# A change to a kernel

A Trainium2 kernel in raw Bass. Each change is traced through the code before it is run; then its result is given, and at the end why.

## The inputs

From the reference program:

~~~python
kernel_name = 'mk_adj_preln_d2_adj_r2_c40eba'
_drawn_inputs = setup_inputs
def setup_inputs(seed: int=0):
    np.random.seed(seed)
    _w = jnp.asarray
    def _rec_inputs():
        import jax
        import jax.numpy as jnp
        _gk = jax.random.key(seed)
        x = -0.0002037 + 1 * jax.random.normal(jax.random.fold_in(_gk, 1), (5000, 128), jnp.float32)
        _a = jax.random.bernoulli(jax.random.fold_in(_gk, 2), 0.0032, (5000, 5000))
        _af = _a.astype(jnp.float32)
        adj = _af
        return (x, adj)
    x, adj = _rec_inputs()
    def _L0_gnn_setup():
        import jax, jax.numpy as jnp
        import numpy as np
        N = 5000
        F = 128
        C = 16
        AL = 0.1
        EPS = 1e-12
        key = jax.random.key(seed)
        k1, k2, k3, k4 = jax.random.split(key, 4)
        A = (jax.random.uniform(k1, (N, N)) > 0.99).astype(jnp.float32)
        x = jax.random.normal(k2, (N, F), dtype=jnp.float32)
        h0 = jax.random.normal(k3, (N, F), dtype=jnp.float32)
        labels = jax.random.randint(k4, (N,), 0, C)
        y = jax.nn.one_hot(labels, C, dtype=jnp.float32)
        return {'input': x, 'A': A, 'h0': h0, 'y': y}
    _L0_gnn_all = _L0_gnn_setup()
    _L0_gnn_in = {k: v for k, v in _L0_gnn_all.items() if k in ('h0', 'y')}
    del _L0_gnn_all
    def _L1_gnn_setup():
        import jax, jax.numpy as jnp
        import numpy as np
        N = 4096
        D = 128
        ALPHA = 0.2
        NEG_INF = -9000000000000000.0
        key = jax.random.key(seed)
        k1, k2, k3, k4, k5, k6 = jax.random.split(key, 6)
        inputs = jax.random.normal(k1, (N, D), dtype=jnp.float32)
        adj = (jax.random.uniform(k2, (N, N)) < 32.0 / N).astype(jnp.float32)
        adj = jnp.maximum(adj, jnp.eye(N, dtype=jnp.float32))
        cmt_weight = jax.random.uniform(k3, (N, 1), dtype=jnp.float32)
        W = jax.random.normal(k4, (D, D), dtype=jnp.float32) * (1.0 / np.sqrt(D))
        a1 = jax.random.normal(k5, (D, 1), dtype=jnp.float32) * 0.1
        a2 = jax.random.normal(k6, (D, 1), dtype=jnp.float32) * 0.1
        return {'inputs': inputs, 'adj': adj, 'cmt_weight': cmt_weight, 'W': W, 'a1': a1, 'a2': a2}
    _L1_gnn_all = _L1_gnn_setup()
    _L1_gnn_in = {k: v for k, v in _L1_gnn_all.items() if k in ('cmt_weight', 'W', 'a1', 'a2')}
    del _L1_gnn_all
    return {'x': x, 'adj': adj, 'L0_gnn_h0': _L0_gnn_in['h0'], 'L0_gnn_y': _L0_gnn_in['y'], 'L1_gnn_cmt_weight': _L1_gnn_in['cmt_weight'], 'L1_gnn_W': _L1_gnn_in['W'], 'L1_gnn_a1': _L1_gnn_in['a1'], 'L1_gnn_a2': _L1_gnn_in['a2']}
def setup_inputs(seed=0):
    import zlib
    import numpy as np
    out = dict(_drawn_inputs(seed))
    spreads = {}
    factors = {'L1_gnn_a1': 3.676}
    for name, (base, spread) in spreads.items():
        noise = np.random.default_rng([zlib.crc32(name.encode()), seed]).standard_normal(out[name].shape)
        drawn = base * np.exp(spread * noise) if base else spread * noise
        out[name] = jnp.asarray(drawn.astype(out[name].dtype))
    for name, factor in factors.items():
        out[name] = (out[name] * factor).astype(out[name].dtype)
    return out
~~~

## The kernel

This version passes the check below. Parts that the changes do not touch are left out, as marked.

~~~python
from contextlib import ExitStack
import concourse.bass as bass
from concourse import mybir
ALU = mybir.AluOpType
ACT = mybir.ActivationFunctionType
F32 = mybir.dt.float32
F16 = mybir.dt.float16
BF16 = mybir.dt.bfloat16
U8 = mybir.dt.uint8
AX = mybir.AxisListType
RMAX = bass.bass_isa.ReduceOp.max
P = 128
N = 5000
F = 128
C = 16
GROUPS = 10
GR = N // GROUPS
T = 4
ST = (GR - P) // (T - 1)
DUP = P - ST
NT = GROUPS * T
GW = T * P
HALF = GROUPS // 2
SLOTS = 5
EPS = 1e-5
L1_EPS = 1e-12
H_SCALE = 1024.0
B_SCALE = 16384.0
SLOPE = 0.2
MIX = 0.9
PAIRS = NT // 2
FIRST = 2 * T
EARLY = NT - T
EARLY_PAIRS = 2
TAIL = (range(0, T - 1), range(T - 1, T))
NEG_ACT = (5,9,13)
F1 = F + 1
TW = 2 * F1 + 1
HT_STEPS, WH_STEPS = (26, 28), (30, 32)
def graph_layers(nc, x, adj, h0, y, w, a1, a2, out, spill, f1_dram):
    with ExitStack() as ctx:
        def sb(name, shape, dt=F32):
            return ctx.enter_context(nc.sbuf_tensor(name, shape, dt))
        def sem(name):
            return ctx.enter_context(nc.semaphore(name))
# ... lines 46 to 60 left out
        def at(lo, n, dt=F32):
            v = arena[:, lo:lo + n]
            return v if dt == F32 else v.bitcast(dt)
        hm = at(0, NT * TW, F16).rearrange("p (k c) -> p k c", k=NT)
        wh = at(0, NT * TW).rearrange("p (k c) -> p k c", k=NT)[:, :, F1:TW]
        xm = hm[:, :, 0:4 * F1].rearrange("p k (m h c) -> p k m h c", m=2, h=2)
        yt = at(10360, 2560, F16)
        abuf = at(12920, 5000, BF16).rearrange("p (s t c) -> p s t c", s=SLOTS, t=T)
        gbuf = at(17920, 1024, F16).rearrange("p (s c) -> p s c", s=4)
        za = at(18944, 1024).rearrange("p (s t c) -> p s t c", s=2, t=T)
        zb = za[:, 0]
        hT = at(19968, 512)
        h0buf = za[:, 1]
        early = mask[:, HALF - 1].rearrange("p k c -> p (k c)")[:, 0:4 * 1000].bitcast(F32)
        ystage = early[:, 0:NT * C].rearrange("p (k c) -> p k c", k=NT)
        wraw, wT, araw = early[:, 640:768], early[:, 768:896], early[:, 896:898]
        stats = stage[:, 0:NT * 6].rearrange("p (k c) -> p k c", k=NT)
        f1b = at(10360, HALF * GW)
        vbuf = at(12920, 2048, BF16).rearrange("p (s j c) -> p s j c", s=4, j=2)
        mpos = at(14968, 2048, BF16).rearrange("p (s j c) -> p s j c", s=4, j=2)
        mneg = at(17016, 2048, BF16).rearrange("p (s j c) -> p s j c", s=4, j=2)
        raw = [v.rearrange("p (t h c) -> p t h c", t=T, h=2)
               for v in (stage[:, :], at(19064, T * 2 * F1))]
        hsb = at(19064, P)
        f1t = [at(12408 + P * i, P) for i in range(2)]
        bcol, dcol, bwc, dwc, sc, ac, cc = (at(20096 + NT * i, NT) for i in range(7))
        mw = at(20416, P)
        pm, gm, sm, hs1 = at(20550, 2), at(20554, 2), at(20558, 8), at(20568, 1)
        f12 = at(20620, 2 * NT)
        f1c, f2c = f12[:, 0:NT], f12[:, NT:2 * NT]
        hsum, top, nf2 = at(20700, 3 * GROUPS), at(20730, 2 * GROUPS), at(20750, NT)
        sums_a = stage[:, 0:T * (F + F1)].rearrange("p (t c) -> p t c", t=T)
        num = raw[0][:, :, 0, :]
        zs = stage[:, :].rearrange("p (t m c) -> p t m c", t=T, m=2)
        ps = ctx.enter_context(nc.psum_tensor("ps", [P, 8, 512], F32))
        bT = [ps[:, b, :].bitcast(BF16)[:, 0:GW] for b in (0, 1)]
        bP = ps[:, 1, :]
        bY = [ps[:, b, :] for b in (2, 3)]
        acc_a = ps[:, 4:8, 0:F + F1]
        acc_b = ps[:, :, 0:2 * F1].rearrange("p (t m) c -> p t m c", m=2)
        x_in = [sem(f"x_in{g}") for g in range(GROUPS)]
        y_in, w_in = sem("y_in"), sem("w_in")
        const_set, ident_set, identb_set = sem("const_set"), sem("ident_set"), sem("identb_set")
        dve_step, pool_step = sem("dve_step"), sem("pool_step")
        yt_raw, yt_set = sem("yt_raw"), sem("yt_set")
        wT_raw, wT_set, wa_raw, wx_set = sem("wT_raw"), sem("wT_set"), sem("wa_raw"), sem("wx_set")
        stats_set, var_set, std_set = sem("stats_set"), sem("var_set"), sem("std_set")
        za_set, za_split, h_set = sem("za_set"), sem("za_split"), sem("h_set")
        h0_in, h0_added = sem("h0_in"), sem("h0_added")
        adj_in = [sem(f"adj_in{i}") for i in range(SLOTS)]
        blk_t, blk_y = sem("blk_t"), sem("blk_y")
        mask_set, g_set = sem("mask_set"), sem("g_set")
        group_done, staged_a, summed_a = sem("group_done"), sem("staged_a"), sem("summed_a")
        x1_set, spilled = sem("x1_set"), sem("spilled")
        var1_set, std1_set, zb_set = sem("var1_set"), sem("std1_set"), sem("zb_set")
        ht_raw, ht_set, wh_raw, wh_out = sem("ht_raw"), sem("ht_set"), sem("wh_raw"), sem("wh_out")
        hs_set, f1t_raw, f1t_set, f1_out, f1_in = (
            sem("hs_set"), sem("f1t_raw"), sem("f1t_set"), sem("f1_out"), sem("f1_in"))
        hsb_set, mean_raw, mw_set = sem("hsb_set"), sem("mean_raw"), sem("mw_set")
        pm_set, gm_set, sm_set, bd_set = sem("pm_set"), sem("gm_set"), sem("sm_set"), sem("bd_set")
        row_set, ac_set, bw_set = sem("row_set"), sem("ac_set"), sem("bw_set")
        zx_set, zx_hi, xm_set = sem("zx_set"), sem("zx_hi"), sem("xm_set")
        neg_step = sem("neg_step")
        reloaded, v_set = sem("reloaded"), sem("v_set")
        mp_set, mn_set, m_used = sem("mp_set"), sem("mn_set"), sem("m_used")
        tile_done, evac, fin = sem("tile_done"), sem("evac"), sem("fin")
        none_set, mean_in, rec_b = sem("none_set"), sem("mean_in"), sem("rec_b")
        relu_set, stage_free = sem("relu_set"), sem("stage_free")
        prep, top_set = sem("prep"), sem("top_set")
        out_ready, out_done = sem("out_ready"), sem("out_done")
        dve_turn, f12_set = sem("dve_turn"), sem("f12_set")
        def rows(src, row0, width, col0=0, ncols=None):
            v = src[bass.ds(row0, GR), :] if not isinstance(row0, int) else src[row0:row0 + GR, :]
            return bass.AP(tensor=v.tensor, offset=v.offset + col0,
                           ap=[[width, P], [ST * width, T], [1, ncols or width]])
        def of_turn(q):
            return (q + HALF) % GROUPS
        def dsn(i, n):
            return slice(i, i + n) if isinstance(i, int) else bass.ds(i, n)
        def one(v, i):
            return v[:, dsn(i, 1)].rearrange("p k c -> p (k c)")
        block = ctx.enter_context(nc.Block())
        @block.sync
        def _(sp):
            def load_f1(q):
                flat = f1_dram[of_turn(q) * T:(of_turn(q) + 1) * T, :]
                sp.dma_start(f1b[:, q % HALF * GW:(q % HALF + 1) * GW],
                             bass.AP(tensor=flat.tensor, offset=flat.offset, ap=[[0, P], [1, GW]])
                             ).then_inc(f1_in, 16)
            for g in range(GROUPS):
                sp.dma_start(xs[:, g * T:(g + 1) * T, :], rows(x, g * GR, F)).then_inc(x_in[g], 16)
            for g in range(GROUPS):
                if g:
                    sp.wait_ge(h0_added, g)
                else:
                    sp.wait_ge(h_set, GROUPS)
                sp.dma_start(h0buf, rows(h0, g * GR, F)).then_inc(h0_in, 16)
                if g < HALF:
                    sp.wait_ge(mask_set, (g + 1) * NT)
# ... lines 160 to 167 left out
                    sp.wait_ge(f1_in, q * 16)
                load_f1(q)
            sp.wait_ge(f1t_set, 2)
            sp.dma_start(f1_dram[EARLY:NT, :], f1t[1][0:NT - EARLY, :]).then_inc(f1_out, 16)
            sp.wait_ge(f1_out, 32)
            sp.wait_ge(f1_in, (HALF - 1) * 16)
            load_f1(HALF - 1)
            for q in range(GROUPS):
                if q < HALF:
                    sp.wait_ge(v_set, (q + 1) * PAIRS)
                    sp.dma_start(mask[:, q].rearrange("p k c -> p (k c)"), spill[q]).then_inc(reloaded, 16)
                    sp.wait_ge(f1_in, (q + HALF) * 16)
                    load_f1(q + HALF)
                    sp.wait_ge(reloaded, (q + 1) * 16)
                if q == HALF - 1:
                    done = range(HALF)
                elif q >= HALF:
                    done = (q,)
                else:
                    done = ()
                for d in done:
                    sp.wait_ge(out_ready, d + (len(TAIL) if d == GROUPS - 1 else 1))
                    g = (d + HALF) % GROUPS
                    o = out[g * GR:(g + 1) * GR, :]
                    sp.dma_start(bass.AP(tensor=o.tensor, offset=o.offset,
                                         ap=[[F, ST], [ST * F, T], [1, F]]),
                                 xs[0:ST, g * T:(g + 1) * T, :]).then_inc(out_done, 16)
                    sp.dma_start(out[g * GR + T * ST:(g + 1) * GR, :], xs[ST:P, g * T + T - 1, :]
                                 ).then_inc(out_done, 16)
            sp.wait_ge(out_done, 16 * 2 * GROUPS)
        @block.gpsimd
        def _(pool):
            nc.gpsimd.memset(ident[:], 0.0).then_inc(pool_step, 1)
            nc.gpsimd.memset(identb[:], 0.0).then_inc(pool_step, 1)
            nc.gpsimd.memset(const[:, 0:1], EPS).then_inc(const_set, 1)
            nc.gpsimd.memset(const[:, 1:2], -2.0).then_inc(const_set, 1)
            pool.wait_ge(pool_step, 2)
            for i, done in ((ident, ident_set), (identb, identb_set)):
                nc.gpsimd.affine_select(out=i[:], in_=i[:], compare_op=ALU.not_equal, fill=1.0,
                                        base=0, pattern=[[-1, P]], channel_multiplier=1).then_inc(done, 1)
            nc.gpsimd.memset(const[:, 3:4], 1.0).then_inc(const_set, 1)
            pool.wait_ge(x_in[4], 16)
            def load(g, i):
                pool.dma_start(abuf[:, i % SLOTS], rows(adj, g * GR, N, i * GR, GR)
                               ).then_inc(adj_in[i % SLOTS], 16)
            def add_parts(p):
                pool.wait_ge(staged_a, p * 2 + 2)
                nc.gpsimd.tensor_tensor(sums_a[:, :, 0:F], sums_a[:, :, 0:F], sums_a[:, :, F1:F + F1],
                                        ALU.add).then_inc(summed_a, 1)
            def low_h(c):
                pool.wait_ge(za_split, 2 * c + 2)
                hg = hm[:, c * T:(c + 1) * T]
                nc.gpsimd.tensor_tensor(hg[:, :, F1:F + F1], za[:, c % 2], hg[:, :, 0:F], ALU.subtract
                                        ).then_inc(h_set, 1)
            for i in range(SLOTS):
                load(0, i)
            low_h(0)
            for i in range(GROUPS):
                if i + 1 < GROUPS:
                    low_h(i + 1)
                pool.wait_ge(blk_t, (i + 1) * T)
                load(0 if i + SLOTS < GROUPS else 1, (i + SLOTS) % GROUPS)
            add_parts(0)
            with pool.Fori(1, GROUPS - 1) as g:
                for i in range(GROUPS):
                    pool.wait_ge(blk_t, g * NT + (i + 1) * T)
                    load(g if i + SLOTS < GROUPS else g + 1, (i + SLOTS) % GROUPS)
                add_parts(g)
            for i in range(SLOTS):
                pool.wait_ge(blk_t, (GROUPS - 1) * NT + (i + 1) * T)
                load(GROUPS - 1, i + SLOTS)
            add_parts(GROUPS - 1)
            for i in range(2):
                pool.wait_ge(pm_set, i + 1)
                nc.gpsimd.partition_all_reduce(gm[:, i:i + 1], pm[:, i:i + 1], P, RMAX).then_inc(gm_set, 1)
            pool.wait_ge(bw_set, 1)
            for c in range(GROUPS):
                if c:
                    pool.wait_ge(xm_set, c)
                nc.gpsimd.tensor_tensor(
                    zs[:, :, 1, :], wh[:, c * T:(c + 1) * T, 0:F1],
                    dwc[:, c * T:(c + 1) * T].unsqueeze(2).to_broadcast([P, T, F1]), ALU.mult
                    ).then_inc(zx_set, 1)
        @block.tensor
        def _(pe):
            pe.wait_ge(ident_set, 1)
            pe.wait_ge(y_in, 16 * T)
            for g in range(GROUPS):
                if g >= 2:
                    pe.wait_ge(yt_set, g - 1)
                for t in range(T):
                    last = nc.tensor.transpose(ps[0:C, g % 2, t * P:(t + 1) * P],
                                               ystage[:, g * T + t, :], ident[:])
                last.then_inc(yt_raw, 1)
            pe.wait_ge(w_in, 48)
            nc.tensor.transpose(ps[:, 4, 0:F], wraw, ident[:]).then_inc(wT_raw, 1)
            pe.wait_ge(wT_set, 1)
            nc.tensor.matmul(ps[:, 5, 0:2], wT, araw, start=True, stop=True).then_inc(wa_raw, 1)
            def fill(g, k, lead=False):
                i = k // T
                if k % T == 0:
                    pe.wait_ge(adj_in[i % SLOTS], g * (16 * GROUPS // SLOTS) + 16 * (i // SLOTS + 1))
                if not lead:
                    pe.wait_ge(mask_set, g * NT + (k - 1))
                for t in range(T):
                    c = ST * (k % T)
                    last = nc.tensor.transpose(bT[k % 2][:, t * P:(t + 1) * P],
                                               abuf[:, i % SLOTS, t, c:c + P], identb[:])
                last.then_inc(blk_t, 1)
            def labels(g, k):
                nc.tensor.matmul(bY[k % 2], yt[0:C, k * P:(k + 1) * P], yt[0:C, dsn(g * GW, GW)],
                                 start=True, stop=True).then_inc(blk_y, 1)
            def add(g, k, first):
                if first and k % T == 0:
                    pe.wait_ge(h_set, k // T + 1)
                pe.wait_ge(g_set, g * NT + (k + 1))
                for t in range(T):
                    if k == 0 and not first and t % 2 == 0:
                        pe.wait_ge(staged_a, g * 2 + (t // 2 - 1))
                    last = nc.tensor.matmul(acc_a[:, t, :], gbuf[:, k % 4, t * P:(t + 1) * P],
                                            hm[:, k, 0:F + F1], start=(k == 0), stop=(k == NT - 1))
                    if k == NT - 1 and t % 2:
                        last.then_inc(group_done, 1)
            def transpose_h(p, part, bank=bP):
                pe.wait_ge(zb_set, p + 1)
                for t in (2 * part, 2 * part + 1):
                    last = nc.tensor.transpose(bank[:, t * P:(t + 1) * P], zb[:, t, :], ident[:])
                last.then_inc(ht_raw, 1)
            def project(p, part, bank=bP):
                pe.wait_ge(ht_set, p * 2 + (part + 1))
                for i in range(2):
                    t = 2 * part + i
                    last = nc.tensor.matmul(bank[:, i * (F + 2):(i + 1) * (F + 2)], hT[:, t * P:(t + 1) * P],
                                            wx[:], start=True, stop=True)
                last.then_inc(wh_raw, 1)
            def group_a(g, first=False, final=False):
                for k in range(NT):
                    ahead = (g if k + 2 < NT else g + 1, (k + 2) % NT)
                    going = not (final and k + 2 >= NT)
                    if not first:
                        if k - 1 in HT_STEPS:
                            pe.wait_ge(ht_set, g * 2 + (HT_STEPS.index(k - 1) - 1))
                        if k - 1 in WH_STEPS:
                            pe.wait_ge(wh_out, g * 2 + (WH_STEPS.index(k - 1) - 1))
                    if going:
                        fill(*ahead)
                    if not first and k in (*HT_STEPS, *WH_STEPS):
                        pe.wait_ge(mask_set, g * NT + (k + 2))
                        if k in HT_STEPS:
                            transpose_h(g - 1, HT_STEPS.index(k))
                        else:
                            project(g - 1, WH_STEPS.index(k))
                    if k == 0 and not first:
                        pe.wait_ge(g_set, g * NT + (k + 1))
                        labels(*ahead)
                    add(g, k, first)
                    if going and (k or first):
                        labels(*ahead)
            pe.wait_ge(identb_set, 1)
            pe.wait_ge(yt_set, GROUPS)
            for k in range(2):
                fill(0, k, True)
                labels(0, k)
            group_a(0, first=True)
            with pe.Fori(1, GROUPS - 1) as g:
                group_a(g)
            group_a(GROUPS - 1, final=True)
            pe.wait_ge(f12_set, 1)
            nc.tensor.transpose(ps[0:EARLY, 2, 0:P], f12[:, 0:EARLY], ident[:]).then_inc(f1t_raw, 1)
            pe.wait_ge(mask_set, GROUPS * NT)
            transpose_h(GROUPS - 1, 0)
            transpose_h(GROUPS - 1, 1, ps[:, 0, :])
            pe.wait_ge(f1t_set, 1)
            for part in range(2):
                project(GROUPS - 1, part, bY[part])
            pe.wait_ge(f12_set, 2)
            nc.tensor.transpose(ps[0:NT - EARLY, 0, 0:P], f1c[:, EARLY:NT], ident[:]).then_inc(f1t_raw, 1)
            pe.wait_ge(f1t_set, 2)
            pe.wait_ge(staged_a, GROUPS * 2)
            def mean_wh():
                pe.wait_ge(hsb_set, 1)
                nc.tensor.matmul(ps[:, 2, 0:F], hsb, wx[:, 0:F], start=True, stop=True).then_inc(mean_raw, 1)
                pe.wait_ge(mw_set, 1)
            mean_wh()
            def turn(q, first=False):
                for p in range(PAIRS):
                    if first and p % 2 == 0:
                        pe.wait_ge(xm_set, p // 2 + 1)
                    pe.wait_ge(mp_set, q * PAIRS + (p + 1))
                    pe.wait_ge(mn_set, q * PAIRS + (p + 1))
                    for t in range(T):
                        if p == 0 and not first:
                            pe.wait_ge(evac, q * T + (t + 1 - T))
                        for j in range(2):
                            k = 2 * p + j
                            for m, src in enumerate((mpos, mneg)):
                                last = nc.tensor.matmul(
                                    acc_b[:, t, m, :], src[:, p % 4, j, t * P:(t + 1) * P],
                                    xm[:, k, m].rearrange("p h c -> p (h c)"),
                                    start=(k == 0), stop=(k == NT - 1))
                        if p == PAIRS - 1:
                            last.then_inc(tile_done, 1)
                    if p < PAIRS - 1:
                        last.then_inc(m_used, 1)
                    else:
                        pe.wait_ge(tile_done, q * T + T)
                        pe.sem_inc(m_used, 1)
            turn(0, first=True)
            with pe.Fori(1, GROUPS) as q:
                turn(q)
        @block.scalar
        def _(act):
            for t in range(T):
                act.dma_start(ystage.rearrange("p (g t) c -> p g t c", t=T)[:, :, t, :],
                              bass.AP(tensor=y.tensor, offset=y.offset + t * ST * C,
                                      ap=[[C, P], [GR * C, GROUPS], [1, C]])).then_inc(y_in, 16)
            act.dma_start(wraw, w).then_inc(w_in, 16)
            act.dma_start(araw[:, 0:1], a1).then_inc(w_in, 16)
            act.dma_start(araw[:, 1:2], a2).then_inc(w_in, 16)
            def deviation_0(i, lo, hi):
                act.wait_ge(var_set, i + 1)
                nc.scalar.activation(inv[:, lo:hi], mv[:, lo:hi, 1], ACT.Sqrt, bias=const[:, 0:1]
                                     ).then_inc(std_set, 1)
            act.wait_ge(const_set, 3)
            deviation_0(0, 0, FIRST)
            for g in range(GROUPS):
                act.wait_ge(yt_raw, g + 1)
                nc.scalar.copy(yt[0:C, g * GW:(g + 1) * GW], ps[0:C, g % 2, :]).then_inc(yt_set, 1)
            act.wait_ge(wT_raw, 1)
            nc.scalar.copy(wT, ps[:, 4, 0:F]).then_inc(wT_set, 1)
            act.wait_ge(wa_raw, 1)
            nc.scalar.copy(wx[:, F:F + 2], ps[:, 5, 0:2]).then_inc(wx_set, 1)
            nc.scalar.copy(wx[:, 0:F], wraw).then_inc(wx_set, 1)
            def high_h(c):
                act.wait_ge(za_set, c + 1)
                nc.scalar.activation(hm[:, c * T:(c + 1) * T, 0:F], za[:, c % 2], ACT.Relu, scale=H_SCALE
                                     ).then_inc(za_split, 1)
            def full_h(c):
                nc.scalar.activation(za[:, c % 2], za[:, c % 2], ACT.Relu, scale=H_SCALE
                                     ).then_inc(za_split, 1)
            def stage_a(p):
                for b in range(2):
                    act.wait_ge(group_done, p * 2 + (b + 1))
                    nc.scalar.copy(sums_a[:, 2 * b:2 * b + 2, :], acc_a[:, 2 * b:2 * b + 2, :]
                                   ).then_inc(staged_a, 1)
            def deviation(p):
                act.wait_ge(var1_set, p + 1)
                nc.scalar.activation(inv[:, dsn(p * T, T)], mv[:, dsn(p * T, T), 1], ACT.Sqrt,
                                     bias=const[:, 0:1]).then_inc(std1_set, 1)
            def relu_h(p, part, bank=bP):
                act.wait_ge(ht_raw, p * 2 + (part + 1))
                c = slice(2 * part * P, 2 * (part + 1) * P)
                nc.scalar.activation(hT[:, c], bank[:, c], ACT.Relu).then_inc(ht_set, 1)
            def collect(p, part, bank=bP):
                act.wait_ge(wh_raw, p * 2 + (part + 1))
                nc.scalar.copy(wh[:, dsn(p * T + 2 * part, 2), :],
                               bank[:, 0:2 * (F + 2)].rearrange("p (t c) -> p t c", t=2)
                               ).then_inc(wh_out, 1)
            def group_a(g, first=False, over=False):
                for k in range(NT):
                    if k == 0 and over:
                        act.wait_ge(spilled, g * 16 - 16 * (HALF - 1))
                    if not first and k - 2 in HT_STEPS:
                        relu_h(g - 1, HT_STEPS.index(k - 2))
                    act.wait_ge(blk_t, g * NT + (k + 1))
                    nc.scalar.activation(mask[:, dsn(g % HALF, 1), k, :].rearrange("p s c -> p (s c)"),
                                         bT[k % 2], ACT.Copy, scale=2.0).then_inc(mask_set, 1)
                    if first and k % T < 2 and k // T + 1 < GROUPS:
                        (high_h, full_h)[k % T](k // T + 1)
                    if not first:
                        if k == 1:
                            stage_a(g - 1)
                        if k == 15:
                            deviation(g - 1)
                        if k - 2 in WH_STEPS:
                            collect(g - 1, WH_STEPS.index(k - 2))
            high_h(0)
            full_h(0)
            deviation_0(1, FIRST, NT)
            group_a(0, first=True)
            with act.Fori(1, HALF) as g:
                group_a(g)
            with act.Fori(HALF, GROUPS) as g:
                group_a(g, over=True)
            stage_a(GROUPS - 1)
            act.wait_ge(f1t_raw, 1)
            nc.scalar.copy(f1t[0][0:EARLY, :], ps[0:EARLY, 2, 0:P]).then_inc(f1t_set, 1)
            deviation(GROUPS - 1)
            nc.scalar.activation(const[:, 2:3], const[:, 0:1], ACT.Exp)
            for part, bank in enumerate((bP, ps[:, 0, :])):
                relu_h(GROUPS - 1, part, bank)
            for part in range(2):
                collect(GROUPS - 1, part, bY[part])
            def hi_features(c):
                if c:
                    act.wait_ge(xm_set, c)
                for t in range(T):
                    k = c * T + t
                    last = nc.scalar.activation(zs[:, t, 0, :], wh[:, k, 0:F1], ACT.Copy,
                                                scale=bwc[:, k:k + 1])
                last.then_inc(zx_set, 1)
                act.wait_ge(zx_set, 2 * c + 2)
                nc.scalar.copy(xm[:, c * T:(c + 1) * T, :, 0, :], zs).then_inc(zx_hi, 1)
            def positive(q, p, first):
                act.wait_ge(v_set, q * PAIRS + (p + 1))
# ... lines 473 to 485 left out
            def evacuate(q):
                act.wait_ge(stage_free, q + 1)
                g4 = of_turn(q) * T
                for t in range(T):
                    act.wait_ge(tile_done, q * T + (t + 1))
                    for m, factor in enumerate((ac, cc)):
                        last = nc.scalar.activation(raw[m][:, t].rearrange("p h c -> p (h c)"),
                                                    acc_b[:, t, m, :], ACT.Copy,
                                                    scale=factor[:, dsn(g4 + t, 1)])
                    last.then_inc(evac, 1)
            def edgeless(q, part=0, tiles=range(T)):
                act.wait_ge(none_set, q + 1 + part)
                for t in tiles:
                    last = nc.scalar.activation(raw[1][:, t, 0, 0:F], mw, ACT.Copy,
                                                scale=den[:, 0, t:t + 1])
                last.then_inc(mean_in, 1)
            def divide(q, part=0, tiles=range(T)):
                act.wait_ge(rec_b, q + 1 + part)
                for t in tiles:
                    last = nc.scalar.activation(num[:, t, 0:F], num[:, t, 0:F], ACT.Relu, scale=rec[:, t:t + 1])
                last.then_inc(relu_set, 1)
# ... lines 507 to 529 left out
            act.wait_ge(f1t_raw, 2)
            nc.scalar.copy(f1t[1][0:NT - EARLY, :], ps[0:NT - EARLY, 0, 0:P]).then_inc(f1t_set, 1)
            for p in range(1, EARLY_PAIRS):
                positive(0, p, True)
# ... lines 534 to 537 left out
                turn(q)
            evacuate(GROUPS - 1)
            for i, tiles in enumerate(TAIL):
                edgeless(GROUPS - 1, i, tiles)
                divide(GROUPS - 1, i, tiles)
        @block.vector
        def _(dve):
            step = [0]
            def chain(ins):
                step[0] += 1
                ins.then_inc(dve_step, 1)
                dve.wait_ge(dve_step, step[0])
            chain(nc.vector.memset(hm[:, :, F:F1], 1.0))
            nc.vector.memset(hm[0:DUP].rearrange("p (g t) c -> p g t c", t=T)[:, :, 1:T, F], 0.0)
            def statistics(g):
                if g < GROUPS:
                    dve.wait_ge(x_in[g], 16)
                    for k in range(g * T, g * T + T):
                        last = nc.vector.bn_stats(stats[:, k, :], xs[:, k, :])
                    last.then_inc(stats_set, 1)
            def aggregate(g):
                dve.wait_ge(stats_set, g + 1)
                for k in range(g * T, g * T + T):
                    last = nc.vector.bn_aggr(mv[:, k, :], stats[:, k, :])
                if g in (FIRST // T - 1, GROUPS - 1):
                    last.then_inc(var_set, 1)
            def newton(lo, n):
                i, t, v = inv[:, lo:lo + n], tmp[:, 0:n], mv[:, lo:lo + n, 1]
                chain(nc.vector.reciprocal(t, i))
                chain(nc.vector.scalar_tensor_tensor(t, v, EPS, t, ALU.add, ALU.mult))
                chain(nc.vector.tensor_tensor(t, t, i, ALU.add))
                chain(nc.vector.tensor_scalar(t, t, 0.5, None, ALU.mult))
                chain(nc.vector.reciprocal(i, t))
                chain(nc.vector.memset(i[0:DUP].rearrange("p (g t) -> p g t", t=T)[:, :, 1:T], 0.0))
            def normalise(dst, g, tiles=range(T)):
                for t in tiles:
                    k = g * T + t
                    last = nc.vector.tensor_scalar(dst[:, t, :], one(xs, k), mv[:, dsn(k, 1), 0],
                                                   inv[:, dsn(k, 1)], ALU.subtract, ALU.mult)
                return last
            def rows_0(c, tiles=range(T)):
                if c >= 2 and 0 in tiles:
                    dve.wait_ge(h_set, c - 1)
                last = normalise(za[:, c % 2], c, tiles)
                if T - 1 in tiles:
                    last.then_inc(za_set, 1)
            def recip(p):
                dve.wait_ge(staged_a, p * 2 + 2)
                nc.vector.tensor_scalar(rec[:], sums_a[:, :, F], L1_EPS, H_SCALE / MIX, ALU.max, ALU.mult
                                        ).then_inc(prep, 1)
            def recip2(p):
                dve.wait_ge(prep, p * PREP + 1)
                nc.vector.reciprocal(rec[:], rec[:]).then_inc(prep, 1)
            def add_h0(p, half):
                dve.wait_ge(h0_in, p * 16 + 16)
                xg = xs[:, dsn(p * T + 2 * half, 2), :].rearrange("p t c -> p (t c)")
                last = nc.vector.scalar_tensor_tensor(
                    xg, h0buf[:, 2 * half:2 * half + 2].rearrange("p t c -> p (t c)"), 1.0 - MIX, xg,
                    ALU.mult, ALU.add)
                if half:
                    last.then_inc(h0_added, 1)
            def update(p, t):
                if t == 0:
                    dve.wait_ge(h0_added, p + 1)
                    dve.wait_ge(prep, p * PREP + 2)
                    dve.wait_ge(summed_a, p + 1)
                xk = one(xs, p * T + t)
                nc.vector.scalar_tensor_tensor(xk, sums_a[:, t, 0:F], rec[:, t:t + 1], xk,
                                               ALU.mult, ALU.add).then_inc(x1_set, 1)
            def moments(p, t):
                dve.wait_ge(x1_set, p * T + (t + 1))
                dve.sem_inc(dve_turn, 1)
                nc.vector.bn_stats(stats1[:, t, :], one(xs, p * T + t)).then_inc(prep, 1)
            def gather(p):
                dve.wait_ge(prep, p * PREP + 6)
                dve.sem_inc(dve_turn, 1)
                for t in range(T):
                    last = nc.vector.bn_aggr(mv1[:, t, :], stats1[:, t, :])
                last.then_inc(prep, 1)
            def keep(p):
                dve.wait_ge(prep, p * PREP + 7)
                nc.vector.tensor_copy(mv[:, dsn(p * T, T), :], mv1[:, :, :]).then_inc(var1_set, 1)
            def newton_step(p, i):
                if i == 0:
                    dve.wait_ge(std1_set, p + 1)
                else:
                    dve.wait_ge(prep, p * PREP + (7 + i))
                dve.sem_inc(dve_turn, 1)
                for n, make in enumerate(NEWTON):
                    if n == i:
                        make(inv[:, dsn(p * T, T)], tmp[:, 0:T], mv[:, dsn(p * T, T), 1]).then_inc(prep, 1)
            NEWTON = (
                lambda i, t, v: nc.vector.reciprocal(t, i),
                lambda i, t, v: nc.vector.scalar_tensor_tensor(t, v, EPS, t, ALU.add, ALU.mult),
                lambda i, t, v: nc.vector.tensor_tensor(t, t, i, ALU.add),
                lambda i, t, v: nc.vector.tensor_scalar(t, t, 0.5, None, ALU.mult),
                lambda i, t, v: nc.vector.reciprocal(i, t),
            )
            PREP = 12
            def rows_h(p, t):
                if t == 0:
                    dve.wait_ge(prep, p * PREP + PREP)
                last = normalise(zb, p, (t,))
                if t == T - 1:
                    last.then_inc(zb_set, 1)
            def sum_h(p, part):
                dve.wait_ge(ht_set, p * 2 + (part + 1))
                hv = hT.rearrange("p (t c) -> p t c", t=T)
                last = nc.vector.tensor_reduce(hsum[:, dsn(p * 3 + part, 1)],
                                               hv[:, 2 * part:2 * part + 2, DUP:P], AX.XY, ALU.add)
                if part:
                    last = nc.vector.tensor_reduce(hsum[:, dsn(p * 3 + 2, 1)], hv[:, 0, 0:DUP], AX.X,
                                                   ALU.add)
                last.then_inc(hs_set, 1)
            def largest(p, part):
                dve.wait_ge(wh_out, p * 2 + (part + 1))
                nc.vector.tensor_reduce(top[:, dsn(p * 2 + part, 1)], wh[:, dsn(p * T + 2 * part, 2), 0:F],
                                        AX.XY, ALU.max, apply_absolute_value=True).then_inc(top_set, 1)
            PARTS = {
                0: lambda p: add_h0(p, 0), 1: lambda p: add_h0(p, 1), 3: lambda p: recip(p), 4: lambda p: recip2(p),
                5: lambda p: update(p, 0), 6: lambda p: update(p, 1),
                7: lambda p: update(p, 2), 8: lambda p: update(p, 3),
                9: lambda p: moments(p, 0), 10: lambda p: moments(p, 1),
                11: lambda p: moments(p, 2), 12: lambda p: moments(p, 3),
                13: lambda p: gather(p), 14: lambda p: keep(p),
                17: lambda p: newton_step(p, 0), 18: lambda p: newton_step(p, 1),
                19: lambda p: newton_step(p, 2), 20: lambda p: newton_step(p, 3),
                21: lambda p: newton_step(p, 4), 22: lambda p: rows_h(p, 0), 23: lambda p: rows_h(p, 1),
                24: lambda p: rows_h(p, 2), 25: lambda p: rows_h(p, 3),
                HT_STEPS[0] + 3: lambda p: sum_h(p, 0), HT_STEPS[1] + 3: lambda p: sum_h(p, 1),
                WH_STEPS[0] + 3: lambda p: largest(p, 0), WH_STEPS[1] + 3: lambda p: largest(p, 1),
            }
            def group_a(g, first=False):
                for k in range(NT):
                    dve.wait_ge(mask_set, g * NT + (k + 1))
                    dve.wait_ge(blk_y, g * NT + (k + 1))
                    m = mask[:, dsn(g % HALF, 1), k, :].rearrange("p s c -> p (s c)")
                    nc.vector.scalar_tensor_tensor(gbuf[:, k % 4, :], m, 0.5, bY[k % 2],
                                                   ALU.mult, ALU.mult).then_inc(g_set, 1)
                    if first and k // T + 2 < GROUPS:
                        rows_0(k // T + 2, (k % T,))
                    if not first and k in PARTS:
                        PARTS[k](g - 1)
            for g in range(FIRST // T + 1):
                statistics(g)
                if g:
                    aggregate(g - 1)
            for g in range(FIRST // T + 1, FIRST // T + 3):
                statistics(g)
                aggregate(g - 1)
            dve.wait_ge(std_set, 1)
            newton(0, FIRST)
            rows_0(0)
            rows_0(1)
            for g in range(FIRST // T + 3, GROUPS + 1):
                statistics(g)
                aggregate(g - 1)
            dve.wait_ge(std_set, 2)
            newton(FIRST, NT - FIRST)
            group_a(0, first=True)
            with dve.Fori(1, GROUPS) as g:
                group_a(g)
            def compare(q, p, first):
                if p >= 4 or not first:
                    dve.wait_ge(mp_set, q * PAIRS + (p - 3))
                    dve.wait_ge(mn_set, q * PAIRS + (p - 3))
                for j in range(2):
                    k = 2 * p + j
                    m = mask[:, dsn(q % HALF, 1), k, :].rearrange("p s c -> p (s c)")
                    last = nc.vector.scalar_tensor_tensor(
                        vbuf[:, p % 4, j, :], f1b[:, dsn(q % HALF * GW, GW)], nf2[:, k:k + 1], m,
                        ALU.is_gt, ALU.add)
                last.then_inc(v_set, 1)
            def negative(q, p, first):
                dve.wait_ge(v_set, q * PAIRS + (p + 1))
                if p in NEG_ACT and not first:
                    dve.wait_ge(mn_set, q * PAIRS + p)
                    dve.sem_inc(mn_set, 1)
                    return
                if p >= 4 or not first:
                    dve.wait_ge(m_used, q * PAIRS + (p - 3))
                nc.vector.tensor_scalar(mneg[:, p % 4], vbuf[:, p % 4], 2.0, None, ALU.is_equal
                                        ).then_inc(mn_set, 1)
            def columns(lo, hi):
                nc.vector.tensor_copy(f12.rearrange("p (c k) -> p c k", c=2)[:, :, lo:hi],
                                      wh[:, lo:hi, F:F + 2].rearrange("p k c -> p c k")
                                      ).then_inc(f12_set, 1)
                chain(nc.vector.tensor_scalar(nf2[:, lo:hi], wh[:, lo:hi, F + 1], -1.0, None, ALU.mult))
# ... lines 726 to 764 left out
            def low_features(c):
                dve.wait_ge(zx_hi, c + 1)
                xg = xm[:, c * T:(c + 1) * T]
                nc.vector.tensor_tensor(xg[:, :, :, 1, :], zs, xg[:, :, :, 0, :], ALU.subtract
                                        ).then_inc(xm_set, 1)
            FIN = 5
            def add_sums(q):
                dve.wait_ge(evac, q * T + T)
                nc.vector.tensor_tensor(raw[0], raw[0], raw[1], ALU.add).then_inc(fin, 1)
            def add_low(q):
                dve.wait_ge(fin, q * FIN + 1)
                nc.vector.tensor_tensor(num, num, raw[0][:, :, 1, :], ALU.add).then_inc(fin, 1)
            def edgeless(q):
                dve.wait_ge(fin, q * FIN + 2)
                nc.vector.tensor_scalar(den[:, 0, :], num[:, :, F], 0.0, None, ALU.is_equal
                                        ).then_inc(none_set, 1)
            def whole(q):
                dve.wait_ge(none_set, q + 1)
                nc.vector.tensor_tensor(den[:, 1, :], num[:, :, F], den[:, 0, :], ALU.add
                                        ).then_inc(fin, 1)
            def invert(q):
                dve.wait_ge(fin, q * FIN + 3)
                nc.vector.reciprocal(den[:, 1, :], den[:, 1, :]).then_inc(fin, 1)
            def scale_rec(q):
                dve.wait_ge(fin, q * FIN + 4)
                nc.vector.tensor_scalar(rec[:], den[:, 1, :], sm[:, 2:3], None, ALU.mult).then_inc(fin, 1)
            def add_mean(q):
                dve.wait_ge(mean_in, q + 1)
                dve.wait_ge(fin, q * FIN + 5)
                nc.vector.tensor_tensor(num[:, :, 0:F], num[:, :, 0:F], raw[1][:, :, 0, 0:F], ALU.add
                                        ).then_inc(rec_b, 1)
            def result(q):
                dve.wait_ge(relu_set, q + 1)
                xg = xs[:, dsn(of_turn(q) * T, T), :]
                nc.vector.tensor_tensor(xg, xg, num[:, :, 0:F], ALU.add).then_inc(out_ready, 1)
            def free_stage(q):
                dve.wait_ge(out_ready, q + 1)
                dve.sem_inc(stage_free, 1)
            RESULT = {
                5: lambda q: add_sums(q), 6: lambda q: add_low(q), 7: lambda q: edgeless(q),
                8: lambda q: whole(q), 9: lambda q: invert(q), 10: lambda q: scale_rec(q),
                14: lambda q: add_mean(q), 18: lambda q: result(q), 19: lambda q: free_stage(q),
            }
            def turn(q, first=False, back=False):
# ... lines 809 to 849 left out
_INS = ["x", "adj", "L0_gnn_h0", "L0_gnn_y", "L1_gnn_W", "L1_gnn_a1", "L1_gnn_a2"]
def kernel(**inputs):
# ... lines 852 to 856 left out
    for name in _INS:
        a = _np.ascontiguousarray(inputs[name])
        arrays[f"in_{name}_dram"] = a
        args.append(nc.dram_tensor(f"in_{name}_dram", a.shape, mybir.dt.from_np(a.dtype),
                                   kind="ExternalInput").ap())
    out = nc.dram_tensor("out_0_dram", (N, F), F32, kind="ExternalOutput").ap()
    spill = nc.dram_tensor("mask_spill", (HALF, P, NT * GW), U8, kind="Internal").ap()
    f1_dram = nc.dram_tensor("f1_row", (NT, P), F32, kind="Internal").ap()
# ... lines 865 to 868 left out
~~~

## The check

Each version is built for the chip and then run in the instruction-level simulator with its race detector on. The run must end, and the outputs must be finite and agree with the reference within bounds. A version can fail by a data race, a semaphore race, a deadlock, NaN or inf, wrong values, a read of memory that it has not written, or a refusal by the build. The simulator fills memory that was never written with NaN and refuses most reads of bytes that still belong to an earlier tile.

## Change 1, to the kernel above

~~~diff
--- before.py
+++ after.py
@@ -110,7 +110,8 @@
         adj_in = [sem(f"adj_in{i}") for i in range(SLOTS)]
         blk_t, blk_y = sem("blk_t"), sem("blk_y")
         mask_set, g_set = sem("mask_set"), sem("g_set")
-        group_done, staged_a, summed_a = sem("group_done"), sem("staged_a"), sem("summed_a")
+        group_done, summed_a = sem("group_done"), sem("summed_a")
+        staged_a, staged_v = sem("staged_a"), sem("staged_v")
         x1_set, spilled = sem("x1_set"), sem("spilled")
         var1_set, std1_set, zb_set = sem("var1_set"), sem("std1_set"), sem("zb_set")
         ht_raw, ht_set, wh_raw, wh_out = sem("ht_raw"), sem("ht_set"), sem("wh_raw"), sem("wh_out")
@@ -211,7 +212,8 @@
                 pool.dma_start(abuf[:, i % SLOTS], rows(adj, g * GR, N, i * GR, GR)
                                ).then_inc(adj_in[i % SLOTS], 16)
             def add_parts(p):
-                pool.wait_ge(staged_a, p * 2 + 2)
+                pool.wait_ge(staged_a, p + 1)
+                pool.wait_ge(staged_v, p + 1)
                 nc.gpsimd.tensor_tensor(sums_a[:, :, 0:F], sums_a[:, :, 0:F], sums_a[:, :, F1:F + F1],
                                         ALU.add).then_inc(summed_a, 1)
             def low_h(c):
@@ -283,7 +285,7 @@
                 pe.wait_ge(g_set, g * NT + (k + 1))
                 for t in range(T):
                     if k == 0 and not first and t % 2 == 0:
-                        pe.wait_ge(staged_a, g * 2 + (t // 2 - 1))
+                        pe.wait_ge(staged_v if t else staged_a, g)
                     last = nc.tensor.matmul(acc_a[:, t, :], gbuf[:, k % 4, t * P:(t + 1) * P],
                                             hm[:, k, 0:F + F1], start=(k == 0), stop=(k == NT - 1))
                     if k == NT - 1 and t % 2:
@@ -343,7 +345,8 @@
             pe.wait_ge(f12_set, 2)
             nc.tensor.transpose(ps[0:NT - EARLY, 0, 0:P], f1c[:, EARLY:NT], ident[:]).then_inc(f1t_raw, 1)
             pe.wait_ge(f1t_set, 2)
-            pe.wait_ge(staged_a, GROUPS * 2)
+            pe.wait_ge(staged_a, GROUPS)
+            pe.wait_ge(staged_v, GROUPS)
             def mean_wh():
                 pe.wait_ge(hsb_set, 1)
                 nc.tensor.matmul(ps[:, 2, 0:F], hsb, wx[:, 0:F], start=True, stop=True).then_inc(mean_raw, 1)
@@ -406,10 +409,8 @@
                 nc.scalar.activation(za[:, c % 2], za[:, c % 2], ACT.Relu, scale=H_SCALE
                                      ).then_inc(za_split, 1)
             def stage_a(p):
-                for b in range(2):
-                    act.wait_ge(group_done, p * 2 + (b + 1))
-                    nc.scalar.copy(sums_a[:, 2 * b:2 * b + 2, :], acc_a[:, 2 * b:2 * b + 2, :]
-                                   ).then_inc(staged_a, 1)
+                act.wait_ge(group_done, p * 2 + 1)
+                nc.scalar.copy(sums_a[:, 0:2, :], acc_a[:, 0:2, :]).then_inc(staged_a, 1)
             def deviation(p):
                 act.wait_ge(var1_set, p + 1)
                 nc.scalar.activation(inv[:, dsn(p * T, T)], mv[:, dsn(p * T, T), 1], ACT.Sqrt,
@@ -581,8 +582,12 @@
                 last = normalise(za[:, c % 2], c, tiles)
                 if T - 1 in tiles:
                     last.then_inc(za_set, 1)
+            def stage_v(p):
+                dve.wait_ge(group_done, p * 2 + 2)
+                nc.vector.tensor_copy(sums_a[:, 2:4, :], acc_a[:, 2:4, :]).then_inc(staged_v, 1)
             def recip(p):
-                dve.wait_ge(staged_a, p * 2 + 2)
+                dve.wait_ge(staged_a, p + 1)
+                dve.wait_ge(staged_v, p + 1)
                 nc.vector.tensor_scalar(rec[:], sums_a[:, :, F], L1_EPS, H_SCALE / MIX, ALU.max, ALU.mult
                                         ).then_inc(prep, 1)
             def recip2(p):
@@ -654,7 +659,7 @@
                 nc.vector.tensor_reduce(top[:, dsn(p * 2 + part, 1)], wh[:, dsn(p * T + 2 * part, 2), 0:F],
                                         AX.XY, ALU.max, apply_absolute_value=True).then_inc(top_set, 1)
             PARTS = {
-                0: lambda p: add_h0(p, 0), 1: lambda p: add_h0(p, 1), 3: lambda p: recip(p), 4: lambda p: recip2(p),
+                0: lambda p: stage_v(p), 1: lambda p: add_h0(p, 0), 2: lambda p: add_h0(p, 1), 3: lambda p: recip(p), 4: lambda p: recip2(p),
                 5: lambda p: update(p, 0), 6: lambda p: update(p, 1),
                 7: lambda p: update(p, 2), 8: lambda p: update(p, 3),
                 9: lambda p: moments(p, 0), 10: lambda p: moments(p, 1),
~~~

### Trace

**Step 1. Hunks in order.**
- Semaphores: `staged_v` is new; `group_done`, `staged_a`, `summed_a` stay.
- Pool `add_parts(p)`: waits `staged_a >= p+1` and `staged_v >= p+1`.
- PE `add`: at k == 0, t = 0 waits `staged_a >= g`; t = 2 waits `staged_v >= g`.
- PE tail: waits both at `GROUPS`.
- ACT `stage_a(p)`: copies only tiles 0:2 (PSUM banks 4, 5) after `group_done >= 2p+1`.
- DVE: new `stage_v(p)` copies tiles 2:4 (banks 6, 7) after `group_done >= 2p+2`; `recip` waits both.
- `PARTS`: key 0 is `stage_v`; `add_h0` moves from keys 0, 1 to 1, 2.

**Step 2. Counts.** `stage_a(p)` increments `staged_a` once, so after p it reads p+1. `stage_v(p)` does the same for `staged_v`. PE in group g needs p = g-1 staged: value g. For g = 1 both waits need 1; for g = 5, 5; for g = 9, 9. The old t = 0 wait was 2g-1 and the old t = 2 wait was 2g, so each half keeps its own gate. Each semaphore has one incrementing engine and no clear, so no foreign increment can meet a wait. `group_done` has two increments per group, at t = 1 and t = 3 of k = 39. It is only waited on by two engines, with thresholds 2p+1 and 2p+2.

**Step 3. Is bank data complete at each read?** ACT at 2p+1 has tiles 0 and 1 finished. DVE at 2p+2 has t = 3 finished. `if k == NT - 1 and t % 2: last.then_inc(group_done, 1)` attaches to the matmul itself, and the Trainium skill's TensorE page states that matmuls start and complete in program order, so t = 2 is finished too.

**Step 4. Can two engines meet in one bank?** `acc_a = ps[:, 4:8, 0:F + F1]`. ACT reads 4, 5 while DVE reads 6, 7. PE meanwhile uses banks 0, 1 for transposes and 2, 3 for labels. PE's next write to bank 4 or 5 is t = 0, 1 of k = 0, behind `staged_a >= g`; to bank 6 or 7 it is t = 2, 3, behind `staged_v >= g`. The next `group_done` increments come after those writes. The PSUM page's rule that different engines must keep off one bank and quadrant is met by these waits.

**Step 5. Does the new DVE wait close a cycle?** Trace g = 1. PE, in group 0 at k = 38, runs `fill(1, 0)`, `add(0, 38)`, `labels(1, 0)`. At k = 39 it runs `fill(1, 1)`, needing `mask_set >= 40`, then `add(0, 39)`, needing `g_set >= 40`, then `labels(1, 1)`. DVE at k = 0 of group 1 needs `mask_set >= 41` and `blk_y >= 41`; both come from work PE has issued and ACT's k = 0 mask. It produces `g_set` 41, then `stage_v(0)` waits `group_done >= 2`, supplied by `add(0, 39)`, whose inputs are already present.
PE then starts group 1: `fill(1, 2)` needs `mask_set >= 41`, then `g_set >= 41`, `labels(1, 2)`, and `add(1, 0)`. Its t = 0 gate needs ACT to pass k = 1, which needs `blk_t >= 42`, given by `fill(1, 1)`. Its t = 2 gate needs `stage_v(0)`, which depends on nothing later. No cycle. For g = 5 the numbers shift by 160 and by 8, with the same order. In group 9 p = 8, and `group_done >= 18` comes from group 8.

**Step 6. `sums_a` hazards.** `stage_v(p)` writes columns 514 to 1027 of `stage`. Earlier users are pool's `add_parts(p-1)`, DVE's `recip(p-1)` and `update(p-1, t)`. DVE had waited `summed_a >= p` in `update(p-1, 0)`, had waited `prep` for `recip`, and `moments` waits `x1_set` for every `update`. All old reads are therefore known complete, beyond mere queue order. `stats` takes columns 0 to 239, outside the DVE half. ACT's half is disjoint, columns 0 to 513, and ACT's arrival still follows DVE through the mask, `g_set` and `blk_t` chain.

**Step 7. Readers of the new bytes.** Pool waits both semaphores before adding. `recip(p)` waits both before reading column F of four tiles. Pool writes only 0:F, so the concurrent column F read is disjoint. `update` waits `summed_a >= p+1`, which follows both copies. Thus the same-engine copy followed by a read is semaphore-covered, as the VectorE page's DRAIN warning demands.

**Step 8. Moved `add_h0`.** The halves now run at k = 1 and 2; `h0_added` is incremented on the second. `update(p, 0)` at k = 5 waits `h0_added >= p+1`. SP's next h0 load still waits `h0_added`, and `rows_h` at k = 22 writes `za[:, 0]`, not `h0buf`. Key 2 was free and 3, 4 are unchanged. `stage_v` adds no increment to `prep`, so `PREP = 12` still matches 1+1+4+1+5.

**Step 9. Legality.** The copy is fp32 PSUM to fp32 SBUF, [128, 2, 257] on both sides, one PSUM input, starting at partition 0. VectorE may read PSUM. One more semaphore leaves the printed list under the 256 on the core, of which some are reserved.

**Step 10. Last group.** `dve.Fori(1, GROUPS)` reaches only p = 8. ACT prints `stage_a(GROUPS - 1)`. The DVE tail for p = 9 lies in lines left out (726 to 764). If it walks `PARTS` in key order, `stage_v(9)` precedes `recip(9)`, with `group_done >= 20` supplied by PE's final group. A tail that named `recip` directly would leave `staged_v` at 9 and hang PE, pool and DVE. The printed lines do not show which; the same functions live in a table keyed by step, and those lines needed no edit.

**Step 11. Weighing.** No printed line yields a fault. The riskiest new access is DVE's read of banks 6 and 7 against PE's next accumulation, closed by `pe.wait_ge(staged_v if t else staged_a, g)`. The remaining doubt is a hang through the unseen tail. The forecast is a pass.

Verdict before the run: it passes the check (chance of passing: 84 in 100).

### Result

The version passed the check.

## Why change 1 passed

A near version deadlocked:

~~~text
DeadlockException: Deadlock detected!
simulate(): machine quiescent with 34 timeline(s) still parked — deadlock:
  core 0 I-113: parked on SemWait { wait: SyncWait { sync_type: semaphore, id: 173, ant_name: Some("v_set"), wait_mode: sem_ge_imm, wait_value: Some(20), wait_reg: None }, receive_overhead_ns: 0 }
  core 0 I-1983: parked on SemWait { wait: SyncWait { sync_type: semaphore, id: 142, ant_name: Some("staged_a"), wait_mode: sem_ge_imm, wait_value: Some(20), wait_reg: None }, receive_overhead_ns: 12 }
[cut]
~~~

From that version to this one:

~~~diff
--- before.py
+++ after.py
@@ -346,5 +346,6 @@
             nc.tensor.transpose(ps[0:NT - EARLY, 0, 0:P], f1c[:, EARLY:NT], ident[:]).then_inc(f1t_raw, 1)
             pe.wait_ge(f1t_set, 2)
-            pe.wait_ge(staged_a, GROUPS * 2)
+            pe.wait_ge(staged_a, GROUPS)
+            pe.wait_ge(staged_v, GROUPS)
             def mean_wh():
                 pe.wait_ge(hsb_set, 1)
~~~

The change halves what `staged_a` counts. `stage_a(p)` now has one `.then_inc(staged_a, 1)`. ACT calls it for p = 0 to 8 inside its group loops and once more as `stage_a(GROUPS - 1)`, so the semaphore ends at 10. The other half is counted by `staged_v`, from `stage_v(p)` on DVE. Every old threshold of the form "two per group" therefore has to change, including the single wait in the PE tail, outside `add`.

This version has `pe.wait_ge(staged_a, GROUPS)` and `pe.wait_ge(staged_v, GROUPS)` there, both 10. The near version keeps `pe.wait_ge(staged_a, GROUPS * 2)`, which is 20. Its message names exactly that: I-1983 parked on `staged_a` with `wait_value: Some(20)`. Ten increments cannot meet it, so PE never reaches `mean_wh()` or `turn`. The other printed wait, `v_set` at 20, is SP's `sp.wait_ge(v_set, (q + 1) * PAIRS)` for q = 0. It is likely a consequence, since DVE's comparisons depend on masks that PE must consume.

The deciding rule comes from the code and is confirmed by the message: a threshold must not exceed the total of the increments. Inside the groups, `pe.wait_ge(staged_v if t else staged_a, g)` keeps PE's new sums off banks 4 to 7 until each copy is done.

On a chip. No chip run of this version is shown, and a pass in the simulator leaves that open.

The trace in hindsight. The forecast was right. Step 2 decided it with "after p it reads p+1", which gives 10 after p = 9. Step 1 records that the PE tail waits at `GROUPS`, but no step tallies the `staged_a` wait there (step 10 weighs only a `staged_v` left at 9), and step 11 names the bank gate as the riskiest access. The near version broke at the tail wait. The recounted values hold: 2g-1 and 2g for the old gates, `mask_set` 40 and 41, `blk_t` 42, columns 514 to 1027, and 12 increments of `prep`. Step 10 rested on left-out lines and left open whether the tail for p = 9 uses `PARTS`. The pass settles that `staged_v` reaches 10, though not by which code.

To carry over. When a semaphore's increments per group are split between two engines, recount its final total and compare it with every wait on it, above all the single waits placed after the loops.
